# A change to a kernel

A Trainium2 kernel in Tile for eight cores. Each change is traced through the code before it is run; then its result is given, and at the end why.

## The inputs

From the reference program:

~~~python
kernel_name = 'mk_seq_preln_d2_jaxref_r4_dcb6ec'
~~~

The reference program's inputs, by name, type and shape, before any split over the cores:

~~~text
L0_attn_x: bfloat16 [16, 512, 256]
L0_attn_Wqkv: bfloat16 [256, 768]
L0_attn_Wout: bfloat16 [256, 256]
L0_ffn_Wr: bfloat16 [8, 256]
L0_ffn_br: bfloat16 [8]
L0_ffn_Wl1: bfloat16 [8, 256, 1024]
L0_ffn_bl1: bfloat16 [8, 1024]
L0_ffn_Wl2: bfloat16 [8, 512, 256]
L0_ffn_bl2: bfloat16 [8, 256]
L0_ffn_biases_N: bfloat16 [8]
L1_attn_Wq: bfloat16 [256, 256]
L1_attn_bq: bfloat16 [256]
L1_attn_Wk: bfloat16 [256, 256]
L1_attn_bk: bfloat16 [256]
L1_attn_Wv: bfloat16 [256, 256]
L1_attn_bv: bfloat16 [256]
L1_attn_Wo: bfloat16 [256, 256]
L1_attn_bo: bfloat16 [256]
L1_ffn_weight: bfloat16 [256, 256]
~~~

## The kernel

This version passes the check below.

~~~python
import numpy as np
import ml_dtypes
from concourse import mybir
BF = mybir.dt.bfloat16
F32 = mybir.dt.float32
AF = mybir.ActivationFunctionType
ALU = mybir.AluOpType
AX = mybir.AxisListType
T = 512
NT = 4
D = 256
H = 16
E = 8
LIM = 60.0
LAG = 2
def input_shard_spec():
    return {"L0_attn_x": (("core_a", "core_b", "hbm"), None, None)}
def _tables():
    t = np.arange(T, dtype=np.float64)
    half = 8
    theta = 1.0 / 10000.0 ** (np.arange(half) / half)
    fr = np.concatenate([theta, theta])[:, None] * t[None, :]
    cs0 = np.concatenate([np.cos(fr), np.sin(fr)], 0)
    inv = 1.0 / 10000.0 ** (np.arange(0, 16, 2) / 16)
    fr1 = np.repeat(inv, 2)[:, None] * t[None, :]
    base = (np.arange(0, 16, 2) + 0.4 * 16) / (1.4 * 16)
    power = (t - T // 2) / 512.0
    sc = base[:, None] ** power[None, :]
    sc = np.concatenate([sc, sc], 0)
    csq = np.concatenate([np.cos(fr1) * sc, np.sin(fr1) * sc], 0)
    csk = np.concatenate([np.cos(fr1) / sc, np.sin(fr1) / sc], 0)
    f = np.concatenate([np.tile(a, (4, 1)) for a in (cs0, csq, csk)] + [np.tile(np.arange(8.0), (128, 1))], 1).astype(np.float32)
    ident = np.eye(128)
    k = np.arange(128)[:, None]
    q = np.arange(128)[None, :]
    m1 = (q >= k) * 1.0
    m2 = (k > q) * 1.0
    i16 = np.eye(16)
    dup = np.kron(np.eye(4), np.block([[i16, i16], [i16, i16]]))
    ind = np.kron(np.eye(4), np.ones((32, 1)))
    ind8 = np.kron(np.eye(8), np.ones((16, 1)))
    b = np.concatenate([ident, m1, m2, m1, dup, ind, ind8], 1).astype(ml_dtypes.bfloat16)
    return f, b
def kernel(tc, ins, outs):
    nc = tc.nc
    ftab, btab = _tables()
    ftab_d = nc.inline_tensor(ftab, name="ftab")
    btab_d = nc.inline_tensor(btab, name="btab")
    x_d = ins["L0_attn_x"]
    PE, DVE, ACT, POOL, SP = nc.tensor, nc.vector, nc.scalar, nc.gpsimd, nc.sync
    from contextlib import ExitStack
    with ExitStack() as st:
        cp = st.enter_context(tc.sbuf_pool(name="const", bufs=1))
        wk = st.enter_context(tc.sbuf_pool(name="work", bufs=2))
        ps_mm = st.enter_context(tc.psum_pool(name="psmm", bufs=8))
        def mmt(shape, dt=F32):
            return ps_mm.tile(shape, dt, name="mm", tag="mm")
        def rows(name, ap):
            return ap.rearrange("(k p) n -> p k n", p=128)
        xin = [cp.tile([128, NT, D], BF, name=f"xin{s}") for s in range(2)]
        bt = cp.tile([128, 652], BF, name="bt")
        wqkv = cp.tile([128, 2, 768], BF, name="wqkv")
        ft = cp.tile([128, 3, T], F32, name="ft")
        iota8 = cp.tile([128, E], F32, name="iota8")
        wout = cp.tile([128, 2, D], BF, name="wout")
        w1 = [cp.tile([128, 2, 1024], BF, name=f"w1_{e}") for e in range(E)]
        w2 = [cp.tile([128, 4, D], BF, name=f"w2_{e}") for e in range(E)]
        wl_n = cp.tile([128, 4, 2, D], BF, name="wl_n")
        wf_n = cp.tile([128, 2, D], BF, name="wf_n")
        wr_n = cp.tile([E, D], BF, name="wr_n")
        brow = cp.tile([1, 16], BF, name="brow")
        bl1_n = cp.tile([64, 128], BF, name="bl1_n")
        bl2 = cp.tile([E, D], BF, name="bl2")
        bqk_r = cp.tile([8, 4, 32], BF, name="bqk_r")
        bkT = cp.tile([128, 2], BF, name="bkT")
        bo_r = cp.tile([1, D], BF, name="bo_r")
        bk_n = cp.tile([2, 128], BF, name="bk_n")
        xv = x_d.rearrange("s (t p) d -> s p t d", p=128)
        SP.dma_start(out=xin[0][:], in_=xv[0])
        SP.dma_start(out=wqkv[:], in_=ins["L0_attn_Wqkv"].rearrange("(k p) n -> p k n", p=128))
        SP.dma_start(out=bt[:], in_=btab_d[:, :])
        SP.dma_start(out=ft[:, 0], in_=ftab_d[:, 0:T])
        SP.dma_start(out=xin[1][:], in_=xv[1])
        SP.dma_start(out=wout[:], in_=ins["L0_attn_Wout"].rearrange("(k p) n -> p k n", p=128))
        SP.dma_start(out=iota8[:], in_=ftab_d[:, 3 * T : 3 * T + E])
        SP.dma_start(out=wr_n[:], in_=ins["L0_ffn_Wr"][:, :])
        SP.dma_start(out=bl1_n[:], in_=ins["L0_ffn_bl1"].rearrange("e (c p) -> (e c) p", p=128))
        SP.dma_start(out=brow[:, 0:8], in_=ins["L0_ffn_br"][None, :])
        SP.dma_start(out=brow[:, 8:16], in_=ins["L0_ffn_biases_N"][None, :])
        SP.dma_start(out=bl2[:], in_=ins["L0_ffn_bl2"][:, :])
        for e in range(2):
            SP.dma_start(out=w1[e][:], in_=ins["L0_ffn_Wl1"][e].rearrange("(k p) n -> p k n", p=128))
            SP.dma_start(out=w2[e][:], in_=ins["L0_ffn_Wl2"][e].rearrange("(k p) n -> p k n", p=128))
        for i, n in enumerate(("Wq", "Wv", "Wk", "Wo")):
            SP.dma_start(out=wl_n[:, i], in_=ins["L1_attn_" + n].rearrange("(k p) n -> p k n", p=128))
        SP.dma_start(out=bqk_r[0:4, :, 0:16], in_=ins["L1_attn_bq"].rearrange("(c h j) -> c h j", c=4, h=4))
        SP.dma_start(out=bqk_r[4:8, :, 0:16], in_=ins["L1_attn_bv"].rearrange("(c h j) -> c h j", c=4, h=4))
        SP.dma_start(out=bk_n[:], in_=ins["L1_attn_bk"].rearrange("(a p) -> a p", p=128))
        SP.dma_start(out=bo_r[:], in_=ins["L1_attn_bo"][None, :])
        SP.dma_start(out=wf_n[:], in_=ins["L1_ffn_weight"].rearrange("(k p) n -> p k n", p=128))
        SP.dma_start(out=ft[:, 1:3], in_=ftab_d[:, T : 3 * T].rearrange("p (a t) -> p a t", a=2))
        for e in range(2, E):
            SP.dma_start(out=w1[e][:], in_=ins["L0_ffn_Wl1"][e].rearrange("(k p) n -> p k n", p=128))
            SP.dma_start(out=w2[e][:], in_=ins["L0_ffn_Wl2"][e].rearrange("(k p) n -> p k n", p=128))
        ident, M12, M121, dup, ind = bt[:, 0:128], bt[:, 128:384], bt[:, 128:512], bt[:, 512:640], bt[:, 640:644]
        ind8 = bt[:, 644:652]
        M1, M2121 = bt[:, 128:256], bt[:, 256:512]
        ones16 = cp.tile([H, 1], F32, name="ones16")
        DVE.memset(ones16[:], 1.0)
        ok0 = cp.tile([8, 2], F32, name="ok0")
        ok = cp.tile([H, 2], F32, name="ok")
        flag = cp.tile([1, 1], mybir.dt.int32, name="flag")
        ones_r = cp.tile([1, 128], BF, name="ones_r")
        DVE.memset(ones_r[:], 1.0)
        nhalf = cp.tile([128, NT], F32, name="nhalf")
        DVE.memset(nhalf[:], -0.5)
        etile = cp.tile([128, NT], F32, name="etile")
        DVE.memset(etile[:], float(np.exp(1.0)))
        filler = cp.tile([128, T], BF, name="filler")
        DVE.memset(filler[:], 0.0)
        keep_warm = [True]
        def warm(out):
            if keep_warm[0]:
                PE.matmul(out, lhsT=filler[:, 0:128], rhs=filler[:, 0 : out.shape[1]], start=True, stop=True)
        def spin(n):
            p = mmt([128, T])
            for _ in range(n):
                warm(p[:, 0:376])
        spin(13)
        def transp_half(src, xT, tp):
            pt = mmt([128, 2, 256], BF)
            for i in range(2):
                for k in range(2):
                    PE.transpose(pt[:, k, i * 128 : (i + 1) * 128], src[:, i, k * 128 : (k + 1) * 128], ident)
            DVE.tensor_copy(xT[:, :, tp * 256 : (tp + 1) * 256], pt[:])
        class Norm:
            def __init__(self, xs):
                self.xs = xs
                self.mv = wk.tile([128, NT, 2], F32, name="mv", bufs=5)
                self.rstd = wk.tile([128, NT], F32, name="rstd", bufs=5)
                self.xT = wk.tile([128, 2, T], BF, name="xT", bufs=3)
                self.xn = {}
            def moments(self, tp):
                st6 = wk.tile([128, 2, 6], F32, name="st6", bufs=4)
                for i in range(2):
                    DVE.bn_stats(st6[:, i], self.xs[:, tp * 2 + i])
                for i in range(2):
                    DVE.bn_aggr(self.mv[:, tp * 2 + i], st6[:, i])
                r = self.rstd[:, tp * 2 : tp * 2 + 2]
                DVE.tensor_scalar_add(r, self.mv[:, tp * 2 : tp * 2 + 2, 1], 1e-5)
                POOL.tensor_tensor(r, r, nhalf[:, 0:2], ALU.pow)
            def scale(self, tp):
                self.xn[tp] = o = wk.tile([128, 2, D], BF, name="xn", bufs=5)
                for i in range(2):
                    t = tp * 2 + i
                    DVE.tensor_scalar(o[:, i], self.xs[:, t], self.mv[:, t, 0:1], self.rstd[:, t : t + 1], ALU.subtract, ALU.mult)
            def transposed(self, tp):
                transp_half(self.xn[tp], self.xT, tp)
            def steps(self, tp):
                self.moments(tp)
                yield "mom"
                self.scale(tp)
                yield "ln"
                self.transposed(tp)
                yield "xT"
        def attn(s, layer, xs, xo, mask_eng, exact=False):
            if layer == 0:
                wqk, wv, wo, bias, scale, local = wqk0f, wqkv[:, :, 512:768], wout, None, 0.25, True
                tabq = tabk = ft[:, 0]
            else:
                wqk, wv, wo, bias, scale, local = wqk1f, wvo1[:, 0], wvo1[:, 1], bqkT, 1.0 / 16.0, False
                tabq, tabk = ft[:, 1], ft[:, 2]
            ln = va = q32 = kd = on = nmax = oT = mT = None
            guard = layer == 1 and not exact
            def pre(tp):
                nonlocal ln, va, q32, kd, on, nmax, oT
                if tp == 0:
                    ln = Norm(xs)
                yield from ln.steps(tp)
                if tp == 0:
                    va = wk.tile([128, NT, H, 17], BF, name="va")
                    q32 = wk.tile([128, 4, T], BF, name="q32")
                    kd = wk.tile([128, 4, T], BF, name="kd")
                    on = wk.tile([128, NT, D], BF, name="on")
                    oT = wk.tile([128, 2, T], BF, name="oT")
                    if guard:
                        nmax = wk.tile([128, 2, H], BF, name="nmax")
                    POOL.memset(va[:, :, :, 16:17], 1.0)
                proj(0, tp)
                yield "p0"
                dupk(0, tp)
                yield "d0"
                vproj(tp)
                yield "v"
                proj(1, tp)
                yield "p1"
                dupk(1, tp)
                if exact:
                    for c in (2, 3):
                        proj(c, tp)
                        dupk(c, tp)
                yield "d1"
            def half(tp):
                return slice(tp * 256, tp * 256 + 256)
            sqs = {}
            kts = {}
            def squares(c):
                sqs[c] = sq = wk.tile([128, 2, T], BF, name="sq", tag="sq", bufs=2)
                for w, src in ((0, q32), (1, kd)):
                    POOL.tensor_tensor(sq[:, w], src[:, c], src[:, c], ALU.mult)
            def norms(c):
                sq = sqs.pop(c)
                p = mmt([128, 2, 4, NT])
                for w in range(2):
                    for t in range(NT):
                        PE.matmul(p[:, w, :, t], lhsT=sq[:, w, t * 128 : (t + 1) * 128], rhs=ind, start=True, stop=True)
                DVE.tensor_reduce(nmax[:, :, c * 4 : c * 4 + 4], p[:], axis=AX.X, op=ALU.max)
            def verdict():
                p = mmt([H, 2, 128], BF)
                for w in range(2):
                    PE.transpose(p[:, w], nmax[:, w], ident)
                m2 = wk.tile([H, 2], F32, name="m2")
                DVE.tensor_reduce(m2[:], p[:], axis=AX.X, op=ALU.max)
                DVE.tensor_tensor(m2[:, 0:1], m2[:, 0:1], m2[:, 1:2], ALU.mult)
                DVE.tensor_scalar(ok[:, s : s + 1], m2[:, 0:1], (LIM / scale) ** 2, None, ALU.is_le)
            def rowmax():
                rm = wk.tile([128, NT, H], F32, name="rm", bufs=1)
                for h in range(H):
                    b, c = 32 * (h % 4), h // 4
                    for t in range(NT):
                        k0 = max(0, t - 1) * 128 if local else 0
                        n = (t + 1) * 128 - k0
                        p = mmt([128, T])
                        PE.matmul(p[:, 0:n], lhsT=q32[b : b + 32, c, t * 128 : (t + 1) * 128], rhs=kd[b : b + 32, c, k0 : k0 + n], start=True, stop=True, tile_position=(b, 0))
                        sc = wk.tile([128, T], F32, name="sc", tag="xf", bufs=1)
                        DVE.tensor_copy(sc[:, 0:n], p[:, 0:n])
                        POOL.affine_select(out=sc[:, n - 128 : n], in_=sc[:, n - 128 : n], pattern=[[-1, 128]], compare_op=ALU.is_ge, fill=-3.0e38, base=0, channel_multiplier=1)
                        if local and n > 128:
                            POOL.affine_select(out=sc[:, 0:128], in_=sc[:, 0:128], pattern=[[1, 128]], compare_op=ALU.is_ge, fill=-3.0e38, base=-1, channel_multiplier=-1)
                        DVE.tensor_reduce(rm[:, t, h : h + 1], sc[:, 0:n], axis=AX.X, op=ALU.max)
                DVE.tensor_scalar_mul(rm[:], rm[:], -1.0)
                hi = wk.tile([128, NT, 4, 32], BF, name="rmh", tag="sq", bufs=2)
                mT = wk.tile([128, 2, T], BF, name="rmT", bufs=1)
                DVE.memset(hi[:], 0.0)
                rm4 = rm[:][:, :, None, :].to_broadcast([128, NT, 4, H])
                for w in range(2):
                    DVE.tensor_copy(hi[:, :, :, 0:H], rm4)
                    p = mmt([128, T], BF)
                    for t in range(NT):
                        PE.transpose(p[:, t * 128 : (t + 1) * 128], hi[:, t].rearrange("p g h -> p (g h)"), ident)
                    DVE.tensor_copy(mT[:, w], p[:])
                    DVE.tensor_tensor(rm[:], rm[:], hi[:, :, 0, 0:H], ALU.subtract)
                return mT
            def proj(c, tp):
                kts[c, tp] = wk.tile([128, 256], BF, name="kt", bufs=6)
                for dst, tab, w in ((kts[c, tp][:], tabk, 1), (q32[:, c, half(tp)], tabq, 0)):
                    p = mmt([128, 256])
                    for k in range(2):
                        PE.matmul(p[:], lhsT=wqk[:, k, w, c * 128 : (c + 1) * 128], rhs=ln.xT[:, k, half(tp)], start=(k == 0), stop=(k == 1))
                    if bias is None:
                        DVE.tensor_tensor(dst, p[:], tab[:, half(tp)], ALU.mult)
                    else:
                        DVE.scalar_tensor_tensor(dst, p[:], bias[:, w * 4 + c : w * 4 + c + 1], tab[:, half(tp)], ALU.add, ALU.mult)
            def dupk(c, tp):
                p = mmt([128, 256])
                PE.matmul(p[:], lhsT=dup, rhs=kts.pop((c, tp))[:], start=True, stop=True)
                ACT.activation(kd[:, c, half(tp)], p[:], AF.Copy)
            def vproj(tp):
                p = mmt([128, 2, D])
                for i in range(2):
                    t = tp * 2 + i
                    for k in range(2):
                        PE.matmul(p[:, i], lhsT=ln.xT[:, k, t * 128 : (t + 1) * 128], rhs=wv[:, k], start=(k == 0), stop=(k == 1))
                ACT.activation(va[:, tp * 2 : tp * 2 + 2, :, 0:16], p[:].rearrange("p i (h j) -> p i h j", j=16), AF.Copy)
            if local:
                groups = [[[(0, 0, 256, 0), (1, 128, 256, 256)]], [[(1, 256, 384, 0), (2, 256, 512, 128), (3, 384, 512, 384)]]]
            else:
                groups = [[[(0, 0, 256, 0), (1, 128, 256, 256)]], [[(0, 256, 512, 0), (1, 256, 512, 256)], [(2, 256, 512, 0), (3, 384, 512, 256)]]]
            steps = [(hf, c, hp, gi) for hf in range(2) for c in range(4) for hp in range(2) for gi in range(len(groups[hf]))]
            scq = {}
            ocs = {}
            ptiles = {}
            def keep_causal(v, n):
                POOL.affine_select(out=v, in_=v, pattern=[[0, 2], [0, n], [1, 128]] if n > 1 else [[0, 2], [1, 128]], compare_op=ALU.is_ge, fill=0.0, base=0, channel_multiplier=-1)
            def keep_window(v, n):
                POOL.affine_select(out=v, in_=v, pattern=[[0, 2], [0, n], [-1, 128]] if n > 1 else [[0, 2], [-1, 128]], compare_op=ALU.is_ge, fill=0.0, base=-1, channel_multiplier=1)
            def scores(i):
                hf, c, hp, gi = steps[i]
                scs = [mmt([128, T]) for r in range(2)]
                for kb, q0, q1, col in groups[hf][gi]:
                    for r in range(2):
                        b = 32 * (hp * 2 + r)
                        o = scs[r][:, col : col + q1 - q0]
                        PE.matmul(o, lhsT=kd[b : b + 32, c, kb * 128 : (kb + 1) * 128], rhs=q32[b : b + 32, c, q0:q1], start=True, stop=not exact, tile_position=(b, 0))
                        if exact:
                            h = c * 4 + hp * 2 + r
                            sel = ident[b : b + 32, b + h : b + h + 1].to_broadcast([32, 128])
                            for w in range(2):
                                PE.matmul(o, lhsT=sel, rhs=mT[b : b + 32, w, q0:q1], start=False, stop=w == 1, tile_position=(b, 0))
                scq[i] = scs
            def probs(i):
                hf, c, hp, gi = steps[i]
                g = groups[hf][gi]
                ncol = g[-1][3] + g[-1][2] - g[-1][1]
                scs = scq.pop(i)
                pt = wk.tile([128, 2, T], BF, name="pt", tag="pt", bufs=9)
                for r in range(2):
                    ACT.activation(pt[:, r, 0:ncol], scs[r][:, 0:ncol], AF.Exp, scale=scale)
                eng = DVE if (mask_eng == "both" and hp == 0 and (c % 2 == 0 or not local)) or (i >= len(steps) - 2 and not exact) else POOL
                v = pt[:].rearrange("p r (n m) -> p r n m", m=128)
                if local and eng is DVE:
                    m = (M121, M2121)[hf]
                    for r in range(2):
                        DVE.tensor_tensor(pt[:, r, 0:256], pt[:, r, 0:256], m[:, 0:256], ALU.mult)
                        DVE.tensor_tensor(pt[:, r, 256:ncol], pt[:, r, 256:ncol], m[:, 0 : ncol - 256], ALU.mult)
                elif local and hf == 0:
                    keep_causal(v[:, :, 0:3:2], 2)
                    keep_window(v[:, :, 1], 1)
                elif local:
                    keep_window(v[:, :, 0:3:2], 2)
                    keep_causal(v[:, :, 1:4:2], 2)
                elif ncol == 384 and eng is DVE:
                    for r in range(2):
                        w = v[:, r, 0:3:2]
                        DVE.tensor_tensor(w, w, M1[:, None, :].to_broadcast([128, 2, 128]), ALU.mult)
                elif ncol == 384:
                    keep_causal(v[:, :, 0:3:2], 2)
                for r in range(2):
                    for kb, q0, q1, col in g:
                        for qb in range(q0 // 128, q1 // 128):
                            ptiles[hf, c, hp, r, kb, qb] = (pt[:, r], col + qb * 128 - q0)
            def values(i):
                hf, c, hp, gi = steps[i]
                if (hf, c) not in ocs:
                    ocs[hf, c] = mmt([128, T])
                warm(ocs[hf, c][:, 136:T])
                oc = ocs[hf, c][:, 0:136].rearrange("p (q h j) -> p q h j", q=2, h=4)
                for r in range(2):
                    hl = hp * 2 + r
                    for q in range(2):
                        qb = hf * 2 + q
                        kbs = [kb for kb in range(NT) if (hf, c, hp, r, kb, qb) in ptiles]
                        for j, kb in enumerate(kbs):
                            ptt, col = ptiles[hf, c, hp, r, kb, qb]
                            PE.matmul(oc[:, q, hl], lhsT=ptt[:, col : col + 128], rhs=va[:, kb, c * 4 + hl], start=(j == 0), stop=(j == len(kbs) - 1))
                if hp == 1:
                    rec = wk.tile([128, 2, 4], F32, name="rec")
                    DVE.reciprocal(rec[:], oc[:, :, :, 16])
                    DVE.tensor_tensor(
                        on[:, hf * 2 : hf * 2 + 2, c * 64 : (c + 1) * 64].rearrange("p t (h j) -> p t h j", j=16),
                        oc[:, :, :, 0:16],
                        rec[:][:, :, :, None].to_broadcast([128, 2, 4, 16]),
                        ALU.mult,
                    )
            def output(tp):
                p = mmt([128, 2, D])
                for i in range(2):
                    t = tp * 2 + i
                    for k in range(2):
                        PE.matmul(p[:, i], lhsT=oT[:, k, t * 128 : (t + 1) * 128], rhs=wo[:, k], start=(k == 0), stop=(k == 1))
                DVE.tensor_tensor(xo[:, tp * 2 : tp * 2 + 2], p[:], xs[:, tp * 2 : tp * 2 + 2], ALU.add)
            def main():
                nonlocal mT
                if exact:
                    mT = rowmax()
                scores(0)
                yield "sc0"
                pend = []
                for i, (hf, c, hp, gi) in enumerate(steps):
                    if i + 1 < len(steps):
                        scores(i + 1)
                    if not exact and i in (0, 2, 8, 10):
                        proj(2 + i % 8 // 2, i // 8)
                    probs(i)
                    if not exact and i in (1, 3, 9, 11):
                        dupk(2 + i % 8 // 2, i // 8)
                    if bias is not None and i in (1, 2, 9, 10):
                        t = (i - 1) % 8 + i // 8 * 2
                        POOL.tensor_tensor(xs[:, t], xs[:, t], boe[:], ALU.add)
                    if guard and i in (8, 11, 14, 17):
                        squares((i - 8) // 3)
                    if guard and i in (11, 14, 17, 20):
                        norms((i - 11) // 3)
                    if guard and i == 21:
                        verdict()
                    while pend and pend[0] + LAG <= i:
                        values(pend.pop(0))
                    if gi == len(groups[hf]) - 1:
                        pend.append(i)
                    if i == 10:
                        transp_half(on[:, 0:2], oT, 0)
                    if i == 11:
                        output(0)
                    yield "exp"
                while pend:
                    values(pend.pop(0))
                    yield "val"
                transp_half(on[:, 2:4], oT, 1)
                yield "oT"
                output(1)
                yield "out"
            return pre(0), pre(1), main()
        def router(xT, xloT, tp):
            shp = [128, 2, E]
            p = mmt(shp)
            for i in range(2):
                n = 0
                for src, o in ((xT, tp * 256), (xloT, 0)):
                    for k in range(2):
                        PE.matmul(p[:, i], lhsT=src[:, k, o + i * 128 : o + (i + 1) * 128], rhs=wrT[:, k], start=(n == 0), stop=(n == 3))
                        n += 1
            l = wk.tile(shp, F32, name="lg")
            lb = wk.tile(shp, F32, name="lb")
            DVE.tensor_tensor(l[:], p[:], brb[:, None, 0:8].to_broadcast(shp), ALU.add)
            DVE.tensor_tensor(lb[:], l[:], brb[:, None, 8:16].to_broadcast(shp), ALU.add)
            m8 = wk.tile([128, 2, 8], F32, name="m8")
            i8 = wk.tile([128, 2, 8], mybir.dt.uint32, name="i8")
            for t in range(2):
                DVE.max(m8[:, t], lb[:, t])
            for t in range(2):
                DVE.max_index(i8[:, t], m8[:, t], lb[:, t])
            yield
            fi = wk.tile([128, 2, 2], F32, name="fi")
            DVE.tensor_copy(fi[:], i8[:, :, 0:2])
            o1 = wk.tile(shp, F32, name="o1")
            o2 = wk.tile(shp, F32, name="o2")
            io = iota8[:, None, :].to_broadcast(shp)
            DVE.tensor_tensor(o1[:], io, fi[:, :, 0:1].to_broadcast(shp), ALU.is_equal)
            DVE.tensor_tensor(o2[:], io, fi[:, :, 1:2].to_broadcast(shp), ALU.is_equal)
            POOL.tensor_tensor(lb[:], o2[:], o1[:], ALU.subtract)
            POOL.tensor_tensor(l[:], l[:], lb[:], ALU.mult)
            yield
            w = wk.tile([128, 2], F32, name="lm")
            DVE.reduce_sum(w[:], l[:], axis=AX.X)
            POOL.tensor_tensor(w[:], etile[:, 0:2], w[:], ALU.pow)
            POOL.tensor_scalar_add(w[:], w[:], 1.0)
            yield
            DVE.reciprocal(w[:], w[:])
            ew = wk.tile(shp, F32, name="ew")
            POOL.tensor_tensor(lb[:], lb[:], w[:][:, :, None].to_broadcast(shp), ALU.mult)
            POOL.tensor_tensor(ew[:], o2[:], lb[:], ALU.subtract)
            ewb = wk.tile(shp, BF, name="ewb")
            POOL.tensor_copy(ewb[:], ew[:])
            yield ew
            pT = mmt([E, 256], BF)
            for t in range(2):
                PE.transpose(pT[:, t * 128 : (t + 1) * 128], ewb[:, t], ident)
            ewT = wk.tile([E, 256], BF, name="ewT")
            DVE.tensor_copy(ewT[:], pT[:])
            yield ewT
        def moe(s, xs):
            ln = None
            def pre(tp):
                nonlocal ln
                if tp == 0:
                    ln = Norm(xs)
                yield from ln.steps(tp)
            def main():
                for tp in range(2):
                    hi = ln.xn[tp]
                    rt = None
                    for g in range(2):
                        hs = []
                        for e in range(4 * g, 4 * g + 4):
                            h = wk.tile([128, 4, 256], BF, name="h", bufs=6)
                            hs.append(h)
                            for c in range(4):
                                ab = mmt([128, 2, 256])
                                for i in range(2):
                                    for k in range(2):
                                        PE.matmul(ab[:, i], lhsT=w1[e][:, k, i * 512 + c * 128 : i * 512 + (c + 1) * 128], rhs=ln.xT[:, k, tp * 256 : tp * 256 + 256], start=(k == 0), stop=(k == 1))
                                sl = wk.tile([128, 256], BF, name="sl", bufs=4)
                                ACT.activation(sl[:], ab[:, 0], AF.Silu, bias=bl1T[:, e, c : c + 1])
                                DVE.scalar_tensor_tensor(h[:, c], ab[:, 1], bl1T[:, e, 4 + c : 5 + c], sl[:], ALU.add, ALU.mult)
                                n = e * 4 + c
                                if n == 0:
                                    xf = wk.tile([128, 2, D], F32, name="xf", bufs=1)
                                    lo = wk.tile([128, 2, D], BF, name="xlo", bufs=1)
                                    nb = wk.tile([128, 2], F32, name="nb")
                                    DVE.scalar_tensor_tensor(nb[:], ln.mv[:, tp * 2 : tp * 2 + 2, 0], -1.0, ln.rstd[:, tp * 2 : tp * 2 + 2], ALU.mult, ALU.mult)
                                if n in (1, 3):
                                    i = n // 2
                                    t = tp * 2 + i
                                    ACT.activation(xf[:, i], xs[:, t], AF.Identity, bias=nb[:, i : i + 1], scale=ln.rstd[:, t : t + 1])
                                    POOL.tensor_tensor(lo[:, i], xf[:, i], hi[:, i], ALU.subtract)
                                if n == 6:
                                    xloT = wk.tile([128, 2, 256], BF, name="xloT", bufs=1)
                                    transp_half(lo, xloT, 0)
                                if n == 8:
                                    rt = router(ln.xT, xloT, tp)
                                    next(rt)
                                if n in (9, 11):
                                    next(rt)
                                if n == 14:
                                    ew = next(rt)
                                if n == 20:
                                    ewT = next(rt)
                                yield "w1"
                        if g == 1:
                            p = mmt([128, 2, D])
                            for i in range(2):
                                PE.matmul(p[:, i], lhsT=ewT[:, i * 128 : (i + 1) * 128], rhs=bl2[:], start=True, stop=True)
                            DVE.tensor_tensor(xs[:, tp * 2 : tp * 2 + 2], p[:], xs[:, tp * 2 : tp * 2 + 2], ALU.add)
                        for e in range(4 * g, 4 * g + 4):
                            h = hs[e % 4]
                            p = mmt([128, 2, D])
                            for i in range(2):
                                for c in range(4):
                                    PE.matmul(p[:, i], lhsT=h[:, c, i * 128 : (i + 1) * 128], rhs=w2[e][:, c], start=(c == 0), stop=(c == 3))
                            for i in range(2):
                                t = tp * 2 + i
                                DVE.scalar_tensor_tensor(xs[:, t], p[:, i], ew[:, i, e : e + 1], xs[:, t], ALU.mult, ALU.add)
                            yield "w2"
            return pre(0), pre(1), main()
        wqk0 = cp.tile([128, 2, 2, H, 32], BF, name="wqk0")
        for k in range(2):
            src = wqkv[:, k, 0:512].rearrange("p (w h j) -> p w h j", w=2, j=16)
            ACT.activation(wqk0[:, k, :, :, 0:16], src, AF.Copy)
            ACT.activation(wqk0[:, k, :, :, 16:24], src[:, :, :, 8:16], AF.Copy, scale=-1.0)
            ACT.activation(wqk0[:, k, :, :, 24:32], src[:, :, :, 0:8], AF.Copy)
        wqk0f = wqk0[:].rearrange("p k w h j -> p k w (h j)")
        xa = [cp.tile([128, NT, D], F32, name=f"xa{s}") for s in range(2)]
        wrT = cp.tile([128, 2, E], BF, name="wrT")
        brb = cp.tile([128, 16], F32, name="brb")
        bl1T = cp.tile([128, E, 8], F32, name="bl1T")
        def prep_moe():
            p = mmt([128, 2, E], BF)
            for k in range(2):
                PE.transpose(p[:, k], wr_n[:, k * 128 : (k + 1) * 128], ident[0:E, 0:E])
            DVE.tensor_copy(wrT[:], p[:])
            p = mmt([128, 16])
            PE.matmul(p[:], lhsT=ones_r[:], rhs=brow[:], start=True, stop=True)
            DVE.tensor_copy(brb[:], p[:])
            p = mmt([128, 64], BF)
            PE.transpose(p[:], bl1_n[:], ident[0:64, 0:64])
            DVE.tensor_copy(bl1T[:].rearrange("p e c -> p (e c)"), p[:])
        def bound0():
            p = mmt([128, 2, 2, 128])
            for w in range(2):
                for c in range(2):
                    for k in range(2):
                        a = wqkv[:, k, w * 256 + c * 128 : w * 256 + c * 128 + 128]
                        PE.matmul(p[:, w, c], lhsT=a, rhs=a, start=(k == 0), stop=(k == 1))
            g = wk.tile([128, 2, 2, 128], BF, name="g", tag="sq", bufs=2)
            ACT.activation(g[:], p[:], AF.Square)
            p = mmt([8, 2, 2, 128])
            PE.matmul(p[:].rearrange("h w c n -> h (w c n)"), lhsT=ind8, rhs=g[:].rearrange("p w c n -> p (w c n)"), start=True, stop=True)
            gs = wk.tile([8, 4, 8, 16], F32, name="gs", bufs=1)
            mask = ident[0:8, 0:8]
            DVE.tensor_tensor(gs[:], p[:].rearrange("h w c (n j) -> h (w c) n j", j=16), mask[:, None, :, None].to_broadcast([8, 4, 8, 16]), ALU.mult)
            f4 = wk.tile([8, 2, 2], F32, name="f4", bufs=1)
            DVE.tensor_reduce(f4[:].rearrange("h w c -> h (w c)"), gs[:].rearrange("h a n j -> h a (n j)"), axis=AX.X, op=ALU.add)
            DVE.tensor_tensor(f4[:, 0], f4[:, 0], f4[:, 1], ALU.mult)
            DVE.tensor_scalar(ok0[:], f4[:, 0], (LIM / 64.0) ** 4, None, ALU.is_le)
        wqk1 = cp.tile([128, 2, 2, H, 32], BF, name="wqk1")
        wvo1 = cp.tile([128, 2, 2, D], BF, name="wvo1")
        wqk1f = wqk1[:].rearrange("p k w h j -> p k w (h j)")
        bqkT = cp.tile([128, 8], F32, name="bqkT")
        boe = cp.tile([128, D], F32, name="boe")
        scf = cp.tile([128, 3], F32, name="scf")
        wfT = cp.tile([128, 2, D], BF, name="wfT")
        def prep_l1():
            for i in range(4):
                for k in range(2):
                    p = mmt([128, D], BF)
                    for o in range(2):
                        PE.transpose(p[:, o * 128 : (o + 1) * 128], wl_n[:, i, o, k * 128 : (k + 1) * 128], ident)
                    if i < 2:
                        ACT.activation(wqk1[:, k, i, :, 0:16], p[:].rearrange("p (h j) -> p h j", j=16), AF.Copy)
                        src = p[:].rearrange("p (h j two) -> p h j two", h=H, two=2)
                        dst = wqk1[:, k, i, :, 16:32].rearrange("p h (j two) -> p h j two", two=2)
                        ACT.activation(dst[:, :, :, 0], src[:, :, :, 1], AF.Copy, scale=-1.0)
                        ACT.activation(dst[:, :, :, 1], src[:, :, :, 0], AF.Copy)
                    else:
                        ACT.activation(wvo1[:, i - 2, k], p[:], AF.Copy)
                    yield
            bsrc = bqk_r[:, :, 0:16].rearrange("p h (j two) -> p h j two", two=2)
            bdst = bqk_r[:, :, 16:32].rearrange("p h (j two) -> p h j two", two=2)
            DVE.tensor_scalar_mul(bdst[:, :, :, 0], bsrc[:, :, :, 1], -1.0)
            DVE.tensor_copy(bdst[:, :, :, 1], bsrc[:, :, :, 0])
            yield
            p = mmt([128, 8], BF)
            PE.transpose(p[:], bqk_r[:].rearrange("p h j -> p (h j)"), ident[0:8, 0:8])
            DVE.tensor_copy(bqkT[:], p[:])
            p = mmt([128, 2], BF)
            PE.transpose(p[:], bk_n[:], ident[0:2, 0:2])
            DVE.tensor_copy(bkT[:], p[:])
            yield
            p = mmt([128, D])
            for k in range(2):
                PE.matmul(p[:], lhsT=bkT[:, k : k + 1].to_broadcast([128, 128]), rhs=wvo1[:, 1, k], start=(k == 0), stop=False)
            PE.matmul(p[:], lhsT=ones_r[:], rhs=bo_r[:], start=False, stop=True)
            DVE.tensor_copy(boe[:], p[:])
            yield
        def prep_ffn():
            wab = cp.tile([128, 1], F32, name="wab")
            DVE.tensor_reduce(wab[:], wf_n[:].rearrange("p k n -> p (k n)"), axis=AX.X, op=ALU.add, apply_absolute_value=True)
            onesf = cp.tile([128, 128], F32, name="onesf")
            POOL.memset(onesf[:], 1.0)
            yield
            p = mmt([128, 1])
            PE.matmul(p[:], lhsT=onesf[:], rhs=wab[:], start=True, stop=True)
            DVE.tensor_scalar(scf[:, 0:1], p[:], 1.0 / 65536.0, 1e-5, ALU.mult, ALU.max)
            DVE.tensor_scalar_mul(scf[:, 1:2], scf[:, 0:1], 0.5)
            DVE.tensor_scalar_mul(scf[:, 2:3], scf[:, 0:1], -0.5)
            yield
            t1 = cp.tile([128, 2, D], BF, name="t1")
            t2 = cp.tile([128, 2, D], BF, name="t2")
            DVE.tensor_scalar(t1[:], wf_n[:], scf[:, 1:2], None, ALU.is_gt)
            DVE.tensor_scalar(t2[:], wf_n[:], scf[:, 2:3], None, ALU.is_lt)
            DVE.tensor_tensor(t1[:], t1[:], t2[:], ALU.subtract)
            yield
            for k in range(2):
                p = mmt([128, D], BF)
                for o in range(2):
                    PE.transpose(p[:, o * 128 : (o + 1) * 128], t1[:, o, k * 128 : (k + 1) * 128], ident)
                ACT.activation(wfT[:, k], p[:], AF.Copy)
            yield
        mine = [cp.tile([128, NT * D], BF, name="mine0")] + [cp.tile([128, 2 * D + 16 * h], BF, name=f"mine1{h}") for h in range(2)]
        POOL.memset(mine[2][:, 2 * D :], 0.0)
        def ffn(s, xs):
            ln = Norm(xs)
            for tp in range(2):
                yield from ln.steps(tp)
                xT = ln.xT
                p = mmt([128, 2, D])
                for i in range(2):
                    t = tp * 2 + i
                    for k in range(2):
                        PE.matmul(p[:, i], lhsT=xT[:, k, t * 128 : (t + 1) * 128], rhs=wfT[:, k], start=(k == 0), stop=(k == 1))
                dst = mine[0][:, tp * 512 : tp * 512 + 512] if s == 0 else mine[1 + tp][:, 0:512]
                DVE.scalar_tensor_tensor(dst.rearrange("p (t d) -> p t d", d=D), p[:], scf[:, 0:1], xs[:, tp * 2 : tp * 2 + 2], ALU.mult, ALU.add)
                yield "ffn"
        GROUP = [list(range(8))]
        every = [nc.dram_tensor("every0", [8, 128, NT * D], BF, kind="Internal").ap()]
        every += [cp.tile([128, 8, 2 * D + 16 * h], BF, name=f"every1{h}")[:] for h in range(2)]
        ov = outs[0].rearrange("(r s) (t p) d -> s p r t d", s=2, p=128)
        def flags():
            p = mmt([1, 1])
            oks = [ok0[:, 0:1], ok0[:, 1:2], ok[:, 0:1], ok[:, 1:2]]
            for i, a in enumerate(oks):
                PE.matmul(p[:], lhsT=ones16[0 : a.shape[0]], rhs=a, start=(i == 0), stop=(i == 3))
            DVE.tensor_scalar(mine[2][0:1, 2 * D : 2 * D + 1], p[:], 3 * H - 0.5, None, ALU.is_lt)
        def send(cc, j):
            cc.remote_dma_broadcast_einops(every[j], mine[j][:], remote_sem=cc.sems[j], repeat="R p f -> S R p f" if j == 0 else "R p f -> S p R f")
        def store(j):
            for r in range(8):
                if j == 0:
                    SP.dma_start(out=ov[0][:, r], in_=every[0][r].rearrange("p (t d) -> p t d", d=D))
                else:
                    SP.dma_start(out=ov[1][:, r, j * 2 - 2 : j * 2], in_=every[j][:, r, 0 : 2 * D].rearrange("p (t d) -> p t d", d=D))
        def collect(cc, j):
            cc.wait_inc(cc.sems[j], 16, acquire=[every[j]])
            store(j)
        def drain(gen, n=None):
            k = 0
            for _ in gen:
                k += 1
                if n is not None and k >= n:
                    return
        def until(gen, what, cnt=1):
            for y in gen:
                if y == what:
                    cnt -= 1
                    if cnt == 0:
                        return
        def w1s(m, n=8):
            for _ in range(n):
                next(m)
        def mix(m, a, first=True):
            if first:
                w1s(m)
            done = False
            k = 0
            while not done or k < 4:
                if not done:
                    done = next(a) == "norm"
                if k < 4:
                    next(m)
                    k += 1
        ENGINES = {mybir.EngineType.Activation, mybir.EngineType.PE, mybir.EngineType.DVE, mybir.EngineType.Pool}
        with tc.manual_schedule(engines=ENGINES):
            a0p, a0q, a0 = attn(0, 0, xin[0], xa[0], "both")
            b0p, b0q, b0 = attn(1, 0, xin[1], xa[1], "pool")
            a1p, a1q, a1 = attn(0, 1, xa[0], xa[0], "pool")
            b1p, b1q, b1 = attn(1, 1, xa[1], xa[1], "both")
            map_, maq, ma = moe(0, xa[0])
            mbp, mbq, mb = moe(1, xa[1])
            fa, fb = ffn(0, xa[0]), ffn(1, xa[1])
            pl1, pf = prep_l1(), prep_ffn()
            def run(*gens):
                for g in gens:
                    next(g)
            def side(m, n, *gens):
                gens = list(gens)
                for _ in range(n):
                    next(m)
                    if gens:
                        g = gens.pop(0)
                        if g is not None:
                            next(g, None)
                assert not gens
            run(a0p, a0p, a0q, a0p, a0q, a0p, a0p, a0q, a0)
            run(a0p, b0p, a0p, b0p, a0p)
            prep_moe()
            run(a0, a0q, a0, a0q, a0, a0q, a0, a0q, a0)
            bound0()
            run(a0q, a0, b0p, a0, b0q, a0, b0q, a0, b0p, a0, b0q, a0, b0p, a0, b0p, map_, a0, b0p, map_, a0, b0p, map_, a0)
            run(a0)
            keep_warm[0] = False
            N = None
            side(ma, 16, a0, a0, a0, N, a0, maq, b0q, maq, b0q, maq, b0q, N, b0q, N, b0q, b0)
            run(ma, b0, ma, b0, ma, b0, b0, ma, b0, b0)
            side(ma, 16, N, pl1, pl1, pl1, pl1, pl1, pl1, pl1, pl1)
            run(ma, b0, ma, b0, b0, ma, b0, ma, b0, b0)
            side(ma, 16, N, mbp, pl1, mbp, pl1, mbp, pl1, a1p, pl1, a1p, N, a1p)
            drain(pl1)
            run(ma, b0, ma, b0, ma, b0, ma, b0)
            side(ma, 16, b0, b0, b0, N, b0, mbq, a1p, mbq, a1p, mbq, a1p, N, a1p, N, a1p, a1)
            run(ma, a1, ma, a1, ma, a1, a1, ma, a1)
            side(mb, 16, a1q, None, a1q, None, a1q, None, a1q, None, a1q, None, a1q, None, a1q, None, a1q)
            run(a1, mb, a1, mb, a1, a1, mb, a1, mb)
            side(mb, 16, None, pf, None, pf, None, pf, None, pf)
            drain(pf)
            run(a1, mb, a1, mb, a1, a1, mb, a1, mb, a1)
            side(mb, 16, b1p, None, b1p, None, None, b1p, None, b1p, None, b1p, None, b1p, None, b1p, None, b1p)
            run(a1, mb, a1, mb, a1, a1, mb, a1, a1, mb, a1)
            side(mb, 16)
            run(a1, mb, b1, mb, a1, b1, mb, a1, b1, mb, b1q, a1)
            keep_warm[0] = True
            run(b1, b1q, b1, b1q, b1, b1q, b1q, b1, b1q, b1q, b1, b1q, b1, fa, b1, fa, b1, fa, b1, fa, b1, fa, b1, fa, b1, fa, b1, fa)
        with tc.collective(replica_groups=GROUP, shared_outs=every, sems=3) as cc:
            with tc.manual_schedule(engines=ENGINES):
                send(cc, 0)
                run(fb, b1, fb, b1, fb, b1, fb)
                send(cc, 1)
                run(b1, b1)
                collect(cc, 0)
                run(b1)
                collect(cc, 1)
                run(b1)
                flags()
                until(b1, "val")
                spin(3)
                until(b1, "oT")
                spin(3)
                until(b1, "out")
                spin(3)
                next(fb)
                spin(10)
                until(fb, "xT")
                spin(3)
                drain(fb)
                send(cc, 2)
                collect(cc, 2)
        DVE.tensor_reduce(flag[:], every[2][0:1, :, 2 * D], axis=AX.X, op=ALU.max)
        with tc.If(nc.values_load(flag[0:1, 0:1], min_val=0, max_val=1) > 0):
            for s in range(2):
                for gens in (attn(s, 0, xin[s], xa[s], "pool", exact=True), moe(s, xa[s]), attn(s, 1, xa[s], xa[s], "pool", exact=True)):
                    for g in gens:
                        drain(g)
                drain(ffn(s, xa[s]))
            with tc.collective(replica_groups=GROUP, shared_outs=every, sems=3) as cc:
                for j in range(3):
                    send(cc, j)
                for j in range(3):
                    collect(cc, j)
~~~

## The check

Each version is built for the chip and then run in the instruction-level simulator with its race detector on. The run must end, and the outputs must be finite and agree with the reference within bounds. A version can fail by a data race, a semaphore race, a deadlock, NaN or inf, wrong values, a read of memory that it has not written, or a refusal by the build. The simulator fills memory that was never written with NaN and refuses most reads of bytes that still belong to an earlier tile. Tile gives a tile its slot at its first write; tiles of one tag take their slots in the order in which the code first writes them, while other ready work may be reordered; a deadlock over slots is found when the kernel is built.

## Change 1, to the kernel above

~~~diff
--- before.py
+++ after.py
@@ -616,8 +616,8 @@
                     PE.transpose(p[:, o * 128 : (o + 1) * 128], t1[:, o, k * 128 : (k + 1) * 128], ident)
                 ACT.activation(wfT[:, k], p[:], AF.Copy)
             yield
-        mine = [cp.tile([128, NT * D], BF, name="mine0")] + [cp.tile([128, 2 * D + 16 * h], BF, name=f"mine1{h}") for h in range(2)]
-        POOL.memset(mine[2][:, 2 * D :], 0.0)
+        mine = [cp.tile([128, 2 * D + (16 if j == 3 else 0)], BF, name=f"mine{j}") for j in range(4)]
+        POOL.memset(mine[3][:, 2 * D :], 0.0)
         def ffn(s, xs):
             ln = Norm(xs)
             for tp in range(2):
@@ -628,27 +628,25 @@
                     t = tp * 2 + i
                     for k in range(2):
                         PE.matmul(p[:, i], lhsT=xT[:, k, t * 128 : (t + 1) * 128], rhs=wfT[:, k], start=(k == 0), stop=(k == 1))
-                dst = mine[0][:, tp * 512 : tp * 512 + 512] if s == 0 else mine[1 + tp][:, 0:512]
+                dst = mine[s * 2 + tp][:, 0 : 2 * D]
                 DVE.scalar_tensor_tensor(dst.rearrange("p (t d) -> p t d", d=D), p[:], scf[:, 0:1], xs[:, tp * 2 : tp * 2 + 2], ALU.mult, ALU.add)
                 yield "ffn"
         GROUP = [list(range(8))]
-        every = [nc.dram_tensor("every0", [8, 128, NT * D], BF, kind="Internal").ap()]
-        every += [cp.tile([128, 8, 2 * D + 16 * h], BF, name=f"every1{h}")[:] for h in range(2)]
+        every = [nc.dram_tensor(f"every{j}", [8, 128, 2 * D], BF, kind="Internal").ap() for j in range(2)]
+        every += [cp.tile([128, 8, 2 * D + 16 * h], BF, name=f"every{2 + h}")[:] for h in range(2)]
         ov = outs[0].rearrange("(r s) (t p) d -> s p r t d", s=2, p=128)
         def flags():
             p = mmt([1, 1])
             oks = [ok0[:, 0:1], ok0[:, 1:2], ok[:, 0:1], ok[:, 1:2]]
             for i, a in enumerate(oks):
                 PE.matmul(p[:], lhsT=ones16[0 : a.shape[0]], rhs=a, start=(i == 0), stop=(i == 3))
-            DVE.tensor_scalar(mine[2][0:1, 2 * D : 2 * D + 1], p[:], 3 * H - 0.5, None, ALU.is_lt)
+            DVE.tensor_scalar(mine[3][0:1, 2 * D : 2 * D + 1], p[:], 3 * H - 0.5, None, ALU.is_lt)
         def send(cc, j):
-            cc.remote_dma_broadcast_einops(every[j], mine[j][:], remote_sem=cc.sems[j], repeat="R p f -> S R p f" if j == 0 else "R p f -> S p R f")
+            cc.remote_dma_broadcast_einops(every[j], mine[j][:], remote_sem=cc.sems[j], repeat="R p f -> S R p f" if j < 2 else "R p f -> S p R f")
         def store(j):
             for r in range(8):
-                if j == 0:
-                    SP.dma_start(out=ov[0][:, r], in_=every[0][r].rearrange("p (t d) -> p t d", d=D))
-                else:
-                    SP.dma_start(out=ov[1][:, r, j * 2 - 2 : j * 2], in_=every[j][:, r, 0 : 2 * D].rearrange("p (t d) -> p t d", d=D))
+                src = every[j][r] if j < 2 else every[j][:, r, 0 : 2 * D]
+                SP.dma_start(out=ov[j // 2][:, r, j % 2 * 2 : j % 2 * 2 + 2], in_=src.rearrange("p (t d) -> p t d", d=D))
         def collect(cc, j):
             cc.wait_inc(cc.sems[j], 16, acquire=[every[j]])
             store(j)
@@ -679,7 +677,7 @@
                     next(m)
                     k += 1
         ENGINES = {mybir.EngineType.Activation, mybir.EngineType.PE, mybir.EngineType.DVE, mybir.EngineType.Pool}
-        with tc.manual_schedule(engines=ENGINES):
+        with tc.collective(replica_groups=GROUP, shared_outs=every, sems=4) as cc, tc.manual_schedule(engines=ENGINES):
             a0p, a0q, a0 = attn(0, 0, xin[0], xa[0], "both")
             b0p, b0q, b0 = attn(1, 0, xin[1], xa[1], "pool")
             a1p, a1q, a1 = attn(0, 1, xa[0], xa[0], "pool")
@@ -723,45 +721,45 @@
             side(mb, 16, None, pf, None, pf, None, pf, None, pf)
             drain(pf)
             run(a1, mb, a1, mb, a1, a1, mb, a1, mb, a1)
-            side(mb, 16, b1p, None, b1p, None, None, b1p, None, b1p, None, b1p, None, b1p, None, b1p, None, b1p)
+            side(mb, 16, b1p, fa, b1p, fa, N, b1p, fa, b1p, fa, b1p, N, b1p, N, b1p, N, b1p)
+            send(cc, 0)
             run(a1, mb, a1, mb, a1, a1, mb, a1, a1, mb, a1)
             side(mb, 16)
+            collect(cc, 0)
             run(a1, mb, b1, mb, a1, b1, mb, a1, b1, mb, b1q, a1)
             keep_warm[0] = True
-            run(b1, b1q, b1, b1q, b1, b1q, b1q, b1, b1q, b1q, b1, b1q, b1, fa, b1, fa, b1, fa, b1, fa, b1, fa, b1, fa, b1, fa, b1, fa)
-        with tc.collective(replica_groups=GROUP, shared_outs=every, sems=3) as cc:
-            with tc.manual_schedule(engines=ENGINES):
-                send(cc, 0)
-                run(fb, b1, fb, b1, fb, b1, fb)
-                send(cc, 1)
-                run(b1, b1)
-                collect(cc, 0)
-                run(b1)
-                collect(cc, 1)
-                run(b1)
-                flags()
-                until(b1, "val")
-                spin(3)
-                until(b1, "oT")
-                spin(3)
-                until(b1, "out")
-                spin(3)
-                next(fb)
-                spin(10)
-                until(fb, "xT")
-                spin(3)
-                drain(fb)
-                send(cc, 2)
-                collect(cc, 2)
-        DVE.tensor_reduce(flag[:], every[2][0:1, :, 2 * D], axis=AX.X, op=ALU.max)
+            run(b1, b1q, b1, b1q, b1, b1q, b1q, b1, b1q, b1q, b1, b1q, b1, fa, b1, fa, b1, fa, b1, fa)
+            send(cc, 1)
+            run(b1, fb, b1, fb, b1, fb, b1, fb)
+            send(cc, 2)
+            run(b1, b1)
+            collect(cc, 1)
+            run(b1, b1)
+            collect(cc, 2)
+            run(b1, b1, b1)
+            flags()
+            until(b1, "val")
+            spin(3)
+            until(b1, "oT")
+            spin(3)
+            until(b1, "out")
+            spin(3)
+            next(fb)
+            spin(10)
+            until(fb, "xT")
+            spin(3)
+            drain(fb)
+            send(cc, 3)
+            collect(cc, 3)
+        DVE.tensor_reduce(flag[:], every[3][0:1, :, 2 * D], axis=AX.X, op=ALU.max)
         with tc.If(nc.values_load(flag[0:1, 0:1], min_val=0, max_val=1) > 0):
             for s in range(2):
                 for gens in (attn(s, 0, xin[s], xa[s], "pool", exact=True), moe(s, xa[s]), attn(s, 1, xa[s], xa[s], "pool", exact=True)):
                     for g in gens:
                         drain(g)
                 drain(ffn(s, xa[s]))
-            with tc.collective(replica_groups=GROUP, shared_outs=every, sems=3) as cc:
-                for j in range(3):
+            with tc.collective(replica_groups=GROUP, shared_outs=every, sems=4) as cc:
+                for j in range(4):
                     send(cc, j)
-                for j in range(3):
+                for j in range(4):
                     collect(cc, j)
~~~

### Trace

1. Hunks in order.
 - `mine` becomes four tiles of 512, 512, 512 and 528 columns; the memset moves to `mine[3][:, 512:]`.
 - `ffn` writes `mine[s * 2 + tp]`.
 - `every` becomes two DRAM tensors [8,128,512] and two SBUF tiles [128,8,512] and [128,8,528].
 - `flags`, `send` and `store` are re-indexed to j = 0..3.
 - One `tc.collective(..., sems=4)` now surrounds the whole manual schedule.
 - Four `fa` steps move into the `side` with `b1p`, with `send(cc, 0)` after it and `collect(cc, 0)` after the next `side`.
 - The tail is reordered, the flag is read from `every[3]`, and the fallback loops run over four.

2. Space. Old `mine` columns were 1024+512+528 = 2064; new ones are 512·3+528 = 2064. The SBUF part of `every` keeps 8·512 and 8·528 columns. Growth is nil.

3. Indexing. `store(j)` writes `ov[j // 2][:, r, j % 2 * 2 : ...+2]`: j=0 gives s=0, t 0:2; j=1 gives s=0, t 2:4; j=2 gives s=1, t 0:2; j=3 gives s=1, t 2:4. `ffn` writes tile s·2+tp with tokens tp·2..tp·2+1, so the mapping agrees. For j<2 the source `every[j][r]` is [128,512], split into (2,256); for j≥2 the slice 0:512 drops the flag columns. The einops string with R outermost goes with the [8,128,512] DRAM tensors, and the one with p outermost with SBUF. Shapes close.

4. Does early `fa` read `xa[0]` before layer 1 has written it? `ffn` tp=0 needs `output(0)` of `a1`, run at i=11. Generator `a1` yields "sc0", 24 "exp" (8 steps for hf 0, 16 for hf 1), then one "val" (at i=23 `values(21)` is popped and 23 appended), "oT", "out": 28 in all. Calls before the changed `side`: 1, then 5, 5, 6, total 17, so the last is i=15. `output(0)` is behind it. The `boe` adds hit t=0,1 at i=1,2 and t=2,3 at i=9,10, so nothing later changes t=0,1. The weights are ready: `drain(pf)` ends `wfT` and `scf` just before. Closed with four steps to spare.

5. Does the second half of `fa` wait for `output(1)`? After the `side`, `run` gives `a1` seven calls (24, i=22), and the next `run` four: i=23, "val", "oT", "out". The 28th call performs `output(1)`. Only then does the long `run` call `fa` four more times. `fa` yields 8 in all, 4+4, so `mine[1]` is written before `send(cc, 1)`, and `mine[0]` before `send(cc, 0)`.

6. The list in `side`: b1p, fa, b1p, fa, N, b1p, fa, b1p, fa, b1p, N, b1p, N, b1p, N, b1p is 16 entries, with 8 `b1p`. `assert not gens` holds, and `b1p` finishes its eight yields as before. `mb` still gets 16.

7. Does `fb` start too early now? `b1` calls: 3 in the run with the last `mb`, then 9 in the long run (5 among the `b1q`, 4 with `fa`), total 12, the last being i=10. In `run(b1, fb, ...)` the 13th call is i=11, which issues `output(0)`, and `fb` moments follow. The margin is zero steps, but the order is right, and the tracked read of `xa[1]` waits for that DVE write. Four `fb` calls write `mine[2]` before `send(cc, 2)`. `b1q` totals 1+7 = 8 and completes after `b1` call 8 (i=6); call 9 (i=7) issues `scores(8)`, which needs the second half. Closed.

8. `flags()` needs `ok[:, 1:2]`, written by `verdict()` at i=21, call 23. Calls: 12+4+2+2+3 = 23. Exactly enough. `ok0` and the `a1` verdict are older. The sum is 8+8+16+16 = 48 against 47.5. The flag lands in `mine[3][0, 512]` after the memset. `drain(fb)` writes columns 0:512 of the same tile, then `send(cc, 3)`. All 528 columns are written.

9. Slots. Could `fa`'s early `xT` (bufs=3) find no slot? At its first write the live ones are `mb`'s and `b1`'s. `a1`'s last reader is `proj(5, 1)` at i=10, issued earlier; `ma`'s are done. So `fa` takes the third. `fb`'s `xT` comes after `mb` has yielded all 80 steps (its last four w2 calls precede `keep_warm[0] = True`) and after `fa` ended. `mv` and `rstd` have 5 slots: `mb`, `b1`, `fa` live, plus `a1` finished. `xn` has 5: `mb`'s tp=1 tile is read until n=3, and `b1` and `fa` each add one that dies at its transposes.

10. PSUM, 8 slots. At the `side`, `a1` holds two score banks for step 16 and one `ocs[1,1]`, as at i=15 only `values(13)` has run. `fa` adds a transpose tile and a product tile, each freed by a DVE instruction issued right after its matmuls. `mb` tiles are freed by ACT and DVE in order. Three held of eight leaves five turning over; no cycle appears.

11. Collective. Does any core wait before its own send? Orders are send 0, collect 0, send 1, send 2, collect 1, collect 2, send 3, collect 3; every send j precedes wait j and depends on no later wait. Each j has its own semaphore, so the count of 16 cannot be filled by another transfer; this meets the Trainium skill's warning in the DMA page about two transfers in flight sharing one. Buffers of `every` are written once per collective and are not used earlier, so opening it early exposes no local bytes. The acquired `every[j]` orders the SP stores after the wait. All input loads on SP come before, so a blocked SP holds up only stores.

12. Fallback: `ffn` rewrites all four `mine` tiles, `mine[3]` keeps its flag columns, and a second collective with four semaphores resends. Its writes into `every` follow the earlier stores just as with three. How `tc.collective` sets up its ready signals is not in the printed lines.

13. Weighing. Every count lands, call 13 and call 23 exactly. The riskiest new access is `fa`'s read of `xa[0][:, 0:2]` inside the `side`, closed by `if i == 11: output(0)` already run at call 13 of 17. A residual doubt is the collective spanning the schedule. The forecast is a pass.

Verdict before the run: it passes the check (chance of passing: 83 in 100).

### Result

The version passed the check.

## Why change 1 passed

A near version read memory that it had not written, or went out of bounds:

~~~text
concourse.bass_interp.WorkerFailure: Worker process crashed during simulation: 1 (exit code 1), 2 (exit code 1), 3 (exit code 1), 4 (exit code 1), 6 (exit code 1), 8 (exit code 1)
Worker 1 raised RuntimeError: Attempt to read data for sbuf tensor ok_177 (id: 41) accessed memory that's uninitialized
(The other workers' errors are in this exception's `raised`, and on stderr.)
~~~

From that version to this one:

~~~diff
--- before.py
+++ after.py
@@ -731,5 +731,5 @@
             run(b1, b1q, b1, b1q, b1, b1q, b1q, b1, b1q, b1q, b1, b1q, b1, fa, b1, fa, b1, fa, b1, fa)
             send(cc, 1)
-            run(fb, b1, fb, b1, fb, b1, fb)
+            run(b1, fb, b1, fb, b1, fb, b1, fb)
             send(cc, 2)
             run(b1, b1)
@@ -737,5 +737,5 @@
             run(b1, b1)
             collect(cc, 2)
-            run(b1, b1)
+            run(b1, b1, b1)
             flags()
             until(b1, "val")
~~~

The tightest place is `flags()`, which reads `ok[:, 1:2]`. That column is written only by `verdict()` of layer 1 for sequence 1, under `if guard and i == 21`. Generator `b1` yields "sc0" first, so call n ends at i = n-2 and `verdict()` needs call 23.

In this version the calls before `flags()` are 3 + 9 + 4 + 2 + 2 + 3 = 23, so the verdict is issued just in time; `run(b1, b1, b1)` supplies the last call. The old schedule also reached 23.

The near version has 3 + 9 + 3 + 2 + 2 + 2 = 21 calls and stops at i=19. `flags()` is then issued ahead of `verdict()`, and its matmul reads a column nobody has written. The message names `ok` and not the instruction, but only the matmuls of `flags()` read `ok`, and `a1` had already written column 0, so the reader is the matmul over `ok[:, 1:2]`. Tracking can order a read only after writes issued before it. The rule comes from the code's call order and the message.

The first differing line, `run(b1, fb, ...)`, adds the other missing call and also puts `output(0)` (call 13, i=11) before the first moments of `fb`. With `fb` first, as in the near version, those moments would use `xa[1]` from before `output(0)` adds layer 1's attention; likely wrong values, but the run stopped before any output was compared.

On a chip. No chip run of this version is shown, and a pass in the simulator leaves that open.

The trace in hindsight. The forecast was right. Step 8 decided it: "Calls: 12+4+2+2+3 = 23. Exactly enough", which recounts correctly. Step 7 rightly found zero margin for `output(0)` before `fb`.

Step 9 is false where it says "`a1`'s last reader is `proj(5, 1)` at i=10": `proj(2 + i % 8 // 2, i // 8)` gives `proj(3, 1)` there, as c runs 0 to 3. The time, i=10, is right, so the slot argument stands.

Step 12 noted that how `tc.collective` sets up its ready signals is not in the printed lines. The pass settles, for the simulator, the doubt about a collective spanning the schedule; whether the fallback arm ran is not shown.

To carry over. When a hand-interleaved schedule of generators is reordered, recount the `next` calls each generator has had before every consumer outside it, such as `flags()` reading what `verdict()` writes at a fixed i.
